# A change to a kernel

A Trainium2 kernel in raw Bass. Each change is traced through the code before it is run; then its result is given, and at the end why.

## The inputs

From the reference program:

~~~python
kernel_name = 'mk_flamingo_gated_d1_seqx_r4_7e499d'
~~~

The reference program's inputs, by name, type and shape:

~~~text
x: float32 [16, 128, 512]
ctx_2048: float32 [16, 128, 512]
g_xattn: float32 [1]
g_ffn: float32 [1]
L0_xattn_gamma: float32 []
L0_ffn_down_w: float32 [512, 256]
L0_ffn_down_b: float32 [256]
L0_ffn_up_w: float32 [256, 512]
L0_ffn_up_b: float32 [512]
L0_ffn_router_w: float32 [512, 8]
L0_ffn_router_b: float32 [8]
L0_ffn_shared_w1: float32 [256, 256]
L0_ffn_shared_b1: float32 [256]
L0_ffn_shared_w2: float32 [256, 256]
L0_ffn_shared_b2: float32 [256]
L0_ffn_core_w: float32 [512, 512]
L0_ffn_core_b: float32 [512]
L0_ffn_e0_w1: float32 [256, 256]
L0_ffn_e0_b1: float32 [256]
L0_ffn_e0_w2: float32 [256, 256]
L0_ffn_e0_b2: float32 [256]
L0_ffn_e1_w1: float32 [256, 512]
L0_ffn_e1_b1: float32 [512]
L0_ffn_e1_w2: float32 [512, 256]
L0_ffn_e1_b2: float32 [256]
L0_ffn_e2_w1: float32 [256, 768]
L0_ffn_e2_b1: float32 [768]
L0_ffn_e2_w2: float32 [768, 256]
L0_ffn_e2_b2: float32 [256]
L0_ffn_e3_w1: float32 [256, 1024]
L0_ffn_e3_b1: float32 [1024]
L0_ffn_e3_w2: float32 [1024, 256]
L0_ffn_e3_b2: float32 [256]
L0_ffn_e4_w1: float32 [256, 256]
L0_ffn_e4_b1: float32 [256]
L0_ffn_e4_w2: float32 [256, 256]
L0_ffn_e4_b2: float32 [256]
L0_ffn_e5_w1: float32 [256, 512]
L0_ffn_e5_b1: float32 [512]
L0_ffn_e5_w2: float32 [512, 256]
L0_ffn_e5_b2: float32 [256]
L0_ffn_e6_w1: float32 [256, 768]
L0_ffn_e6_b1: float32 [768]
L0_ffn_e6_w2: float32 [768, 256]
L0_ffn_e6_b2: float32 [256]
L0_ffn_e7_w1: float32 [256, 1024]
L0_ffn_e7_b1: float32 [1024]
L0_ffn_e7_w2: float32 [1024, 256]
L0_ffn_e7_b2: float32 [256]
~~~

## The kernel

This version passes the check below. Parts that the changes do not touch are left out, as marked.

~~~python
from contextlib import ExitStack
import numpy as np
import concourse.bass as bass
from concourse import mybir
F32 = mybir.dt.float32
F16 = mybir.dt.float16
U32 = mybir.dt.uint32
I32 = mybir.dt.int32
ALU = mybir.AluOpType
ACT = mybir.ActivationFunctionType
AX = mybir.AxisListType
P = 128
B, D, L = 16, 128, 512
NH, DH = 8, 16
QUADS = NH // 2
LB = L // P
# ... lines 17 to 19 left out
E = len(HID)
LAT = 256
# ... lines 22 to 24 left out
FIRST = [sum(TILES[:e]) for e in range(E + 1)]
# ... lines 26 to 29 left out
C_CORE = C_DOWN + LB * LAT
C_UP = C_CORE + LB * L
NCOL = C_UP + 2 * L
WCH = NCOL // B
# ... lines 34 to 37 left out
K_ID, K_M1, K_M2, K_ME, K_MO, K_PH, K_IOTA, K_COST, K_E = 0, 128, 256, 384, 385, 386, 388, 396, 428
NCONST = 460
G4 = 4
NG = B // G4
BLK = 256
ROWS = B * D
REGION = ROWS + BLK
DUMP = E * REGION
# ... lines 46 to 54 stand in the diff
    def __init__(self, sem, step=1):
        self.sem, self.step, self.value, self.at = sem, step, 0, {}
    def plan(self, *key, n=1):
        self.value += self.step * n
        self.at[key] = self.value
class Clock:
# ... lines 61 to 63 left out
    def wait(self, tally, *key, apart=False):
        if key not in tally.at:
            assert self.turn is None and key[0] < 0
            return
        v = tally.at[key]
        if self.turn is not None:
            later = (key[0] + self.period,) + key[1:]
            v = v + self.turn * (tally.at[later] - v)
            if apart or self.apart:
                v = self.eng.to_reg(v)
                self.eng.wait_ge(self.setup.sem, self.setup.value)
        self.eng.wait_ge(tally.sem, v)
# ... lines 76 to 96 left out
def half_columns(b1):
    cols = []
    for e in range(E):
        for s in range(HALVES[e]):
            both = np.zeros((P, 8), np.float32)
            n = min(4, TILES[e] - 4 * s)
            both[:, :n] = b1[e][:, 4 * s:4 * s + n]
            both[:, 4:4 + n] = 1
            cols.append(both)
    return cols
def constants():
# ... lines 108 to 116 stand in the diff
    c[:, K_IOTA:K_IOTA + E] = np.arange(E)
# ... lines 118 to 125 stand in the diff
    d[:, K2_ID:K2_ID + B] = 2 * (P * np.arange(B) + np.arange(P)[:, None])
    d[:, K2_DUMP:K2_DUMP + 2] = 2 * (ROWS + P * np.arange(2) + np.arange(P)[:, None])
    packed = [e + 8 * (HALVES[e] - 1) + 16 * HBASE[e] + 256 * FIRST[e] for e in range(E)]
    d[:, K2_PACK:K2_PACK + E] = np.diff([0] + packed)
    return c
def program(nc, x, ctx_kv, gx, gf, gamma, wall, bcol, b2, rw, rb, upb, coreb, const, ones, out):
    x1s = nc.dram_tensor("x1_rows", [B, P, L], F32, kind="Internal").ap()
    us = nc.dram_tensor("u_rows", [B, P, L], F32, kind="Internal").ap()
    sq = nc.dram_tensor("q_scratch", [B, P, PARTS, L], F16, kind="Internal").ap()
    sk = nc.dram_tensor("k_scratch", [B, P, PARTS, L], F16, kind="Internal").ap()
    sd = nc.dram_tensor("den_scratch", [B, 2, NH, L], F32, kind="Internal").ap()
    with ExitStack() as whole:
        ps = lambda n, s, c: c.enter_context(nc.psum_tensor(n, s, F32))
        sb = lambda n, s, d=F32, c=whole: c.enter_context(nc.sbuf_tensor(n, s, d))
        sem = lambda n: whole.enter_context(nc.semaphore(n))
# ... lines 141 to 143 left out
            "X": sb("X", [P, G4, L]), "XA": sb("XA", [P, G4, L]), "u": sb("u", [P, G4, L]),
# ... lines 145 to 164 left out
def attention(nc, c, keep, sb, ps, sem, x, ctx_kv, gx, gf, gamma, wall, const, ones, x1s, us, sq, sk, sd):
    cst, whi, wlo, gate = keep["cst"], keep["whi"], keep["wlo"], keep["gate"]
    ident = cst[:, K_ID:K_ID + P]
    A = lambda n, s, d=F32: sb(n, s, d, c)
    X, XA, u = keep["X"], keep["XA"], keep["u"]
# ... lines 170 to 175 left out
        own = [A(f"{n}{i}", [P, 2, QUADS // 2, L], F16) for n in ("QS", "KS")]
# ... lines 177 to 182 left out
    QS, KS, VT = zip(*pair)
# ... lines 184 to 199 left out
    T = lambda n, step=1: Tally(sem(n), step)
# ... lines 201 to 209 left out
    t_max, t_dve, t_pool = T("dve_max"), T("dve_small"), T("pool")
    t_cst.plan("all")
    STEPS, BEHIND = 8, 7
    def pe_jobs(w):
        jobs = []
        for s in range(STEPS):
            t, n = divmod(STEPS * w + s - BEHIND, STEPS)
            before, m = divmod(STEPS * w + s - BEHIND - 1, STEPS)
# ... lines 218 to 306 left out
    def sync(sp, tail):
        def stack(ck, b, g, side):
            scr, dst, stored = ((sq, QS[b % 2], t_sq), (sk, KS[b % 2], t_sk))[side]
            ck.wait(stored, b)
            ck.wait(t_ring, b - 2, "st", 4 * g + 3, 3)
            for a in range(2):
                src = scr[ck.index(b)].rearrange("(n a g d) r q -> g a (d r) n q", a=2, g=2, d=DH)[g, a]
# ... lines 314 to 328 left out
        def body(ck, w):
# ... lines 330 to 359 left out
            if b < B:
                for side in ((0, 1) if w < 0 else (1, 0)):
                    scr, hl, high, t_, last = ((sq, qhl, 0, t_sq, "ql"), (sk, khl, 1, t_sk, "kl"))[side]
# ... lines 363 to 401 left out
        over_windows(sp, body, tail, apart=True)
    def tensor(pe, tail):
# ... lines 404 to 408 left out
        def body(ck, w):
            if w < 0:
                return
            for kind, b, *rest in pe_jobs(w):
# ... lines 413 to 423 left out
                elif kind == "st":
                    s, j = rest
                    g, lb = s // 4, s % 4
# ... lines 427 to 435 left out
                elif kind == "pv":
                    s, half = rest
                    g, lb = s // 4, s % 4
# ... lines 439 to 457 left out
                else:
# ... lines 459 to 463 left out
                    for n in range(2):
                        lb = 2 * a + n
# ... lines 466 to 468 left out
    def scalar(act, tail):
# ... lines 470 to 481 left out
        def body(ck, w):
            if w < 0:
                return
            row = sums = None
            for kind, b, *rest in pe_jobs(w):
# ... lines 487 to 489 left out
                if kind == "pv":
                    s, half = rest
                    if s % 4 == 3 and half == 1:
                        sums = b, s
                    continue
                key = (b, kind, *rest)
                bank = ring[place[key] % 3]
                ck.wait(t_ring, *key)
                if kind == "st":
# ... lines 499 to 502 left out
                    if row:
                        max_row(ck, *row)
                        row = None
                    if sums:
                        value_sums(ck, *sums)
                        sums = None
                elif kind == "m":
# ... lines 510 to 512 left out
                    row = b, g
                    if w == 0:
                        max_row(ck, *row)
                        row = None
                else:
                    a, = rest
                    src = bank[:, 0:2 * P].rearrange("p (l j g d) -> p l g j d", l=2, g=2, d=DH)
# ... lines 520 to 568 left out
    def gpsimd(pool, tail):
# ... lines 570 to 572 left out
        def job(ck, b, what):
# ... lines 574 to 640 left out
            elif what == "wlo":
                ck.wait(t_pool, b, "whi")
                cols = bass.ds(ck.index(b) * WCH, WCH)
# ... lines 644 to 688 left out
    def scores_read(eng):
        eng.wait_ge(t_max.sem, t_max.value)
# ... lines 691 to 693 left out
def ffn(nc, c, keep, sb, ps, sem, ends, x1s, us, bcol, b2, rw, rb, upb, coreb, const, out):
    cst, whi, wlo, gate = keep["cst"], keep["whi"], keep["wlo"], keep["gate"]
    ident = cst[:, K_ID:K_ID + P]
    A = lambda n, s, d=F32: sb(n, s, d, c)
    X, XA, u = keep["X"], keep["XA"], keep["u"]
# ... lines 699 to 702 left out
    uh, ul = A("uh", [P, LB, L], F16), A("ul", [P, LB, L], F16)
    bc, b2s, rws, rbb, tb, lp, gb, zs, Z = (keep[n] for n in ("bc", "b2s", "rws", "rbb", "tb", "lp", "gb", "zs", "Z"))
    uf = A("uf", [P, LB, L])
    gbs = u[:, :, :].rearrange("p t q -> p (t q)").bitcast(F16)
    gbh, gbl = (gbs[:, k * NT * 32:(k + 1) * NT * 32].rearrange("p (n c) -> p n c", c=32) for k in range(2))
# ... lines 708 to 721 stand in the diff
    bcur = A("bcur", [P, 2, 8])
    meta = [A(f"meta{i}", [P, 2, META]) for i in range(4)]
    gcur, to = A("gcur", [P, 4, 2]), A("to", [P, 2, 2], U32)
    tmp = [v[:, :, :].rearrange("p k q -> p (k q)") for v in (uh, ul)]
# ... lines 726 to 732 stand in the diff
    rows = [A(f"rows{i}", [P, ROW // 2])[:, :].bitcast(F16) for i in range(2)]
    guh, gul = A("guh", [P, LB, L], F16), A("gul", [P, LB, L], F16)
    XB = A("XB", [P, G4, L])
    ysb = [A(f"ysb{i}", [P, 2, LAT]) for i in range(2)]
    acc = A("acc", [P, B, LAT])
# ... lines 738 to 740 left out
    sa = [y[:, :, :].rearrange("p a c -> p (a c)") for y in ysb]
# ... lines 742 to 753 left out
    Y = [ps(f"Y{i}", [P, G4, LAT], c) for i in range(2)]
    EH = [ps(f"EH{i}", [P, 2, L], c) for i in range(2)]
    H = [EH[i // 2][:, i % 2, :] for i in range(4)]
    N = [Y[i // 2][:, 2 * (i % 2):2 * (i % 2) + 2, :].rearrange("p t q -> p (t q)") for i in range(4)]
    RT = [Y[1][:, 2 * i:2 * i + 2, :].rearrange("p t q -> p (t q)").bitcast(F16) for i in range(2)]
    EY = [Y[1][:, 2 * i:2 * i + 2, :] for i in range(2)]
    T = lambda n, step=1: Tally(sem(n), step)
# ... lines 761 to 765 left out
    t_pe, t_act, t_dve, t_pool = T("f_pe"), T("f_act"), T("f_dve"), T("f_pool")
    t_sc = [T(f"scatter_out{i}", 16) for i in range(G4)]
    t_zr = T("zero_rows", 16)
# ... lines 769 to 775 left out
    R_ = lambda names: [("r", n) for n in names]
    route_a = [f"max{t}" for t in range(G4)] + [f"idx{t}" for t in range(G4)] + ["ef", "m1", "m2", "ms", "cs", "ca"]
    route_p = ["psum", "prcp", "q2", "p2s", "dz"]
    route_b = ["rk", "p1", "p2", "sl", "su"]
    route_c = ["e1", "g1", "g2", "G1", "G2", "Gi", "G"]
    tables = ["nf", "nz", "ni", "nb", "H", "c1", "c2", "c3", "ex", "dx", "A", "M1", "r1", "M2", "r2", "pki", "D", "valid",
              "e", "h", "t", "f", "b", "sub", "ro0", "ro1", "ro2", "ro", "wo0", "wo", "bo0", "bo"]
    four = lambda name: [(name, k) for k in range(4)]
    def seq(engine, r):
        cur = lambda ops: [(r, *o) for o in ops if r < NG]
# ... lines 786 to 822 stand in the diff
    for name, tally in ENGINES:
        for o in [o for r in BODIES for o in seq(name, r)]:
            if o[1] != "sc":
                tally.plan(*o)
    for r in range(NG):
# ... lines 828 to 846 left out
    bank = lambda *o: N[early[o]] if o in early else H[place[o] % 4]
# ... lines 848 to 898 left out
    t_z, t_zd, t_zp = T("f_z"), T("f_zd"), T("f_zp")
    def wait(eng, tally, *key):
        tally, key = moved.get((tally, key), (tally, key))
        if key in tally.at:
            eng.wait_ge(tally.sem, tally.at[key])
        else:
            assert key[0] in (-1, NG) or key[0] == "C" and key[1] < 0, key
    def sync(sp):
# ... lines 907 to 937 left out
        def rest():
# ... lines 939 to 943 left out
            def sums(r):
                wait(sp, t_act, r, "acc", 1)
                sp.dma_start(by_token[:, G4 * r:G4 * r + G4, 0, :], acc[:, G4 * r:G4 * r + G4, :]).then_inc(t_as.sem, 16)
            blocks = lambda d: d.rearrange("(a p) c -> p a c", p=P)
            def fillers():
                wait(sp, t_dve, NG - 1, "r", "nz")
                for e in range(E):
                    v = sp.value_load(nz[0:1, e:e + 1], min_val=e * REGION, max_val=e * REGION + ROWS)
                    sp.dma_start(blocks(gsc[bass.ds(v, BLK), :]), blank).then_inc(t_zr.sem, 16)
            for r in range(NG - 1):
                if r >= 1:
                    load_x(r + 1)
                if r == NG - 2:
                    sp.wait_ge(t_zd.sem, 11)
                    sp.dma_start(blocks(gsc[DUMP:DUMP + BLK, :]), blank).then_inc(t_zr.sem, 16)
                if r == 1:
                    sp.wait_ge(t_zd.sem, 9)
# ... lines 961 to 963 left out
                for t in range(G4):
                    if r == 0 and t == 1:
                        load_x(1)
                    if r == NG - 2 and t == 1:
# ... lines 968 to 981 stand in the diff
                if j >= 4:
                    sp.wait_ge(t_gc.sem, t_gc.at[j - 4,])
                    sp.wait_ge(t_to.sem, t_to.at[j - 4,])
# ... lines 985 to 990 stand in the diff
            wait(sp, t_pe, NG - 1, "a", 1)
            xloads = C_ORDER[4:12]
            for j in range(NJ - 3):
                load(j + 3)
# ... lines 995 to 999 left out
            for s in range(2):
                sp.wait_ge(t_ad[s].sem, t_ad[s].value)
# ... lines 1002 to 1015 left out
    def tensor(pe):
        def three(dst, wc, mh, ml, first, last, swap=False, skip=False):
            for n, (a, b) in enumerate(((whi, mh), (wlo, mh), (whi, ml))):
                l, r = (b, a[:, wc]) if swap else (a[:, wc], b)
                m = pe.matmul(dst, l, r, start=first and n == 0, stop=last and n == 2, skip_group_check=skip)
            return m
# ... lines 1022 to 1031 left out
        def read_out(q, name, i):
            if True:
                if name == "lt":
                    wait(pe, t_dve, q, "r", "lred")
                elif name == "core":
                    wait(pe, t_dve, q, "core", i)
                elif name in ("rk", "tot"):
# ... lines 1039 to 1044 stand in the diff
            if (r, name, i) in place:
                bank_free((r, name, i))
                dst = bank(r, name, i)
            elif (r, name, i) in early:
                dst = bank(r, name, i)
                if name != "uT":
                    wait(pe, t_act, 0, "uT", early[0, name, i])
# ... lines 1052 to 1056 left out
            elif name == "lg":
                for k in range(LB):
                    wait(pe, t_act, r, "uT", k)
                    m = pe.matmul(dst[32 * k:32 * k + 32, :], rws[:, k, :], uf[:, k, :], start=True, stop=True)
            elif name == "lt":
                wait(pe, t_act, r, "lg", 0)
                for t in range(G4):
                    m = pe.transpose(dst[:, t * P:t * P + P], lp[:, t * P:t * P + P], ident)
            elif name == "h":
                for k in range(LB):
                    if i == 0:
                        wait(pe, t_act, r, "uh", k)
# ... lines 1069 to 1074 stand in the diff
                        wait(pe, t_pool, r, "gh", k)
                        wait(pe, t_dve, r, "gl", k)
                for k in range(2):
                    c0 = C_W1 + (FIRST[E] + i) * LAT + k * P
                    m = three(dst, slice(c0, c0 + P), gh[:, k, :], gl[:, k, :], k == 0, k == 1)
            elif name == "rt":
                for k in range(2 if i == 0 else 0):
                    wait(pe, t_pool, r, "gh", k)
                    wait(pe, t_dve, r, "gl", k)
                if i >= 2:
                    wait(pe, t_act, r, "row", i - 2)
                elif r >= 1:
                    wait(pe, t_act, r - 1, "row", i + 2)
                for n, g_ in enumerate((gh, gl)):
                    for k in range(2):
                        c0 = (2 * n + k) * P
                        m = pe.transpose(RT[i % 2][:, c0:c0 + P], g_[:, k, i * P:i * P + P], ident16)
            elif name == "rk":
                wait(pe, t_dve, r, "r", "ms")
# ... lines 1094 to 1098 left out
                m = pe.matmul(dst[:, 0:G4 * E].rearrange("p (t e) -> p t e", e=E), everyone,
                              carry[:, r, :].unsqueeze(1).broadcast_to([P, G4, E]), start=False, stop=True, skip_group_check=True)
            elif name == "tot":
                wait(pe, t_dve, r, "r", "ca")
                m = pe.matmul(dst[:, 0:E], everyone, carry[:, NG, :], start=True, stop=True)
# ... lines 1104 to 1126 stand in the diff
        def core(r, i, dst):
            for k in range(LB):
                if i == 0:
                    wait(pe, t_act, r, "guh", k)
                    wait(pe, t_dve, r, "gul", k)
                c0, cols = C_CORE + k * L, slice(i * P, i * P + P)
                m = three(dst, slice(c0, c0 + L), guh[:, k, cols], gul[:, k, cols], k == 0, k == LB - 1, swap=True)
            return m
        def hidden(j, v):
            wait(pe, t_gt[j % 4], j)
            g = gT[j % 4]
            for n in range(2):
                if j >= 2:
                    wait(pe, t_act, "E", j - 2, n)
# ... lines 1141 to 1143 left out
                for s in range(2):
                    tile = 2 * n + s
                    dst = EH[j % 2][:, n, s * BLK:(s + 1) * BLK]
# ... lines 1147 to 1150 left out
        def output(j, v):
# ... lines 1152 to 1156 left out
            for n in range(2):
                wait(pe, t_ah, "E", j, n)
                wait(pe, t_dve, "E", j, n)
                for s in range(2):
                    tile = 2 * n + s
                    wc = bass.ds(v + (C_W2 + tile * LAT), LAT)
                    for a in range(2):
                        cols = slice(a * P, a * P + P)
# ... lines 1165 to 1172 left out
        def logits_0():
            pe.wait_ge(t_in.sem, t_in.value)
            do(0, "lg", 0)
        def rest():
            ends["products"](pe)
            do(0, "h", 1)
            pe.wait_ge(t_z.sem, 3)
            bias_products(0, NT).then_inc(t_z.sem, 1)
            for o in seq("pe", 0):
                if o in early:
                    continue
# ... lines 1184 to 1190 stand in the diff
                    pe.matmul(Y[0][:, 2, :], cst[:, K_M2:K_M2 + P], b2s[:, :], start=False, stop=True).then_inc(t_z.sem, 1)
# ... lines 1192 to 1198 stand in the diff
                if j < NJ:
                    at[j] = pe.value_load(wo[0:1, j:j + 1], min_val=0, max_val=(NT - 4) * LAT)
                    hidden(j, at[j])
                if j >= 1:
                    output(j - 1, at[j - 1])
            for n in range(2):
                wait(pe, t_act, "E", NJ - 1, n)
                wait(pe, t_act, "E", NJ - 2, n)
            for i in range(G4):
                core(NG - 1, i, H[i]).then_inc(t_pe.sem, 1)
            for kind, n in C_STEPS:
                if kind == TURN:
                    wait(pe, sum_of(n), "C", n, "sum")
# ... lines 1212 to 1216 left out
                else:
# ... lines 1218 to 1221 left out
                    for k in range(2):
                        c0 = C_UP + k * L
# ... lines 1224 to 1228 left out
    def scalar(act):
        def do(r, name, i):
            if (r, name, i) in place or (r, name, i) in early:
                src = bank(r, name, i)
# ... lines 1233 to 1252 left out
            elif name == "gu":
                wait(act, t_dve, r, "ul", i)
                wait(act, t_pe, r, "lg", 0)
                wait(act, t_act, r, "uT", i)
                m = act.activation(uf[:, i, :], uf[:, i, :], ACT.Gelu)
            elif name == "guh":
                wait(act, t_act, r, "gu", i)
                wait(act, t_pe, r - 1, "core", G4 - 1)
                m = act.copy(guh[:, i, :], uf[:, i, :])
            elif name == "row":
                wait(act, t_pe, r, "rt", i)
                wait(act, t_sc[i], r - 1, i)
# ... lines 1265 to 1267 left out
            elif name == "pexp":
                wait(act, t_dve, r, "r", "lcl")
                m = act.activation(pe_[:, :, :], lg[:, :, :], ACT.Exp)
            elif name == "e2":
                wait(act, t_dve, r, "r", "dz")
                m = act.activation(red[:, 4, :], red[:, 3, :], ACT.Exp)
# ... lines 1274 to 1285 stand in the diff
                    wait(act, t_sc[2], r, 2)
                    wait(act, t_sc[3], r, 3)
                if r == 0 and i == 1:
                    ends["merged"](act)
                m = act.copy(acc[:, G4 * r + 2 * i:G4 * r + 2 * i + 2, :], Y[0][:, 2 * i:2 * i + 2, :])
            m.then_inc(t_act.sem, 1)
        def columns(j):
            v = act.value_load(bo[0:1, j:j + 1], min_val=0, max_val=8 * (sum(HALVES) - 1))
            if j >= 2:
                wait(act, t_act, "E", j - 2, 1)
            act.copy(bcur[:, j % 2, :], tabs[:, bass.ds(v, 8)]).then_inc(t_bc.sem, 1)
        def gates(j):
# ... lines 1298 to 1301 left out
            act.copy(gcur[:, j % 4, :].unsqueeze(2), meta[j % 4][:, :, bass.ds(v, 1)]).then_inc(t_gc.sem, 1)
        def rest():
            do(0, "e2", 0)
            ends["products"](act)
            for r in BODIES:
                for o in seq("act", r):
                    if r == 0 and o[1] in ("pexp", "e2"):
                        continue
                    if o == (0, "a", 0):
                        ends["sums"](act)
                    do(*o)
# ... lines 1313 to 1321 stand in the diff
            columns(0)
            for j in range(NJ):
                for n in range(2):
                    wait(act, t_pe, "E", j, "h", n)
# ... lines 1326 to 1333 left out
                    m.then_inc(t_act.sem, 1)
                    if j >= 2:
                        wait(act, t_pe, "E", j - 2, "y")
                    wait(act, t_act, "E", j, n)
                    act.copy(ah[j % 2][:, 2 * n:2 * n + 2, :], af[j % 2][:, 2 * n:2 * n + 2, :]).then_inc(t_ah.sem, 1)
# ... lines 1339 to 1342 left out
            for n in range(B):
                wait(act, t_pe, "C", n, TURN)
                wait(act, t_pe, "C", n - 8, FIN)
                act.copy(piece(oh, n), token(n)).then_inc(t_act.sem, 1)
        def biases():
            act.wait_ge(t_in.sem, t_in.value)
            act.activation(gb[:, :], bc[:, 0:NT], ACT.Gelu).then_inc(t_z.sem, 1)
        def exponents_0():
            ends["early"](act)
            do(0, "pexp", 1)
        return {"biases": biases, (B, "sums"): exponents_0}, rest
    def vector(dve):
        wide = lambda v: v.unsqueeze(2).broadcast_to([P, G4, E])
        R = lambda n: red[:, n, :]
# ... lines 1357 to 1362 stand in the diff
            if what == "lred":
                wait(dve, t_pe, r, "lt", 0)
                src = bank(r, "lt", 0).rearrange("p (t k c) -> p t c k", t=G4, k=LB)
                return dve.tensor_reduce(lg[:, :, :], src[:, :, 0:E, :], AX.X, ALU.add)
            if what == "lb":
# ... lines 1368 to 1378 left out
            if what[:3] == "max":
                own("lcl")
                t = int(what[3:])
                return dve.max(t8[:, t, :], lg[:, t, :])
            if what[:3] == "idx":
                own("max" + what[3:])
                t = int(what[3:])
# ... lines 1386 to 1392 stand in the diff
            if what == "prcp":
                own("psum")
                return dve.reciprocal(R(2), R(1))
            if what == "q2":
                return dve.tensor_tensor(pp[:, :, :], pe_[:, :, :], m2[:, :, :], ALU.mult)
            if what == "p2s":
                own("q2")
                return dve.tensor_reduce(R(5), pp[:, :, :], AX.X, ALU.add)
            if what == "dz":
                own("p2s")
                return dve.scalar_tensor_tensor(out=R(3), in0=R(5), scalar=-1.0, in1=R(2), op0=ALU.add, op1=ALU.mult)
# ... lines 1404 to 1410 stand in the diff
                return dve.tensor_tensor(ms[:, :, :], m1[:, :, :], m2[:, :, :], ALU.add)
            if what == "cs":
                own("ms")
                return dve.tensor_reduce(csum[:, :], ms[:, :, :].rearrange("p t e -> p e t"), AX.X, ALU.add)
            if what == "ca":
                own("cs")
                return dve.tensor_tensor(carry[:, r + 1, :], carry[:, r, :], csum[:, :], ALU.add)
            if what == "rk":
                wait(dve, t_pe, r, "rk", 0)
                return dve.tensor_tensor(rk[:, :, :], bank(r, "rk", 0)[:, 0:G4 * E].rearrange("p (t e) -> p t e", e=E),
# ... lines 1421 to 1447 stand in the diff
                return dve.tensor_copy(Gp[:, :, META - 1], cs2[:, K2_ID + G4 * r:K2_ID + G4 * r + G4])
            if what == "G":
# ... lines 1450 to 1456 stand in the diff
            if what == "nz":
                own("nf")
                return dve.tensor_tensor(nz[:, :], nf[:, :], k2(K2_BASE), ALU.add)
            if what == "ni":
# ... lines 1461 to 1551 left out
        def do(r, name, i):
            if name == "uf":
                wait(dve, t_pe, 0, "uT", i)
                m = dve.tensor_copy(uf[:, i, :], bank(0, "uT", i))
            elif name == "lpc":
                dve.wait_ge(t_zp.sem, 1)
                wait(dve, t_pe, 0, "lg", 0)
                m = dve.tensor_copy(lp[:, :], bank(0, "lg", 0))
            elif name == "ul":
                wait(dve, t_act, r, "uT", i)
                wait(dve, t_act, r, "uh", i)
                wait(dve, t_pe, r - 1, "h", 1)
                m = dve.tensor_tensor(ul[:, i, :], uf[:, i, :], uh[:, i, :], ALU.subtract)
            elif name == "gl":
                wait(dve, t_act, r, "h", i)
                wait(dve, t_pool, r, "gh", i)
                m = dve.tensor_tensor(gl[:, i, :], gf_[:, i, :], gh[:, i, :], ALU.subtract)
            elif name == "gul":
                wait(dve, t_act, r, "guh", i)
# ... lines 1571 to 1578 stand in the diff
                wait(dve, t_dve, r, "r", "G")
                wait(dve, t_dve, r, "r", "Gi")
                wait(dve, t_sc[i], r - 1, i)
                m = dve.tensor_copy(row_of(r, i).bitcast(F32)[:, LAT:LAT + META], Gp[:, i, 0:META])
            elif name == "core":
                wait(dve, t_pe, r, "core", i)
                wait(dve, t_xx[r % 2], r)
                src = bank(r, "core", i) if (r, "core", i) in place else H[i]
                m = dve.scalar_tensor_tensor(out=xb[r][:, i, :], in0=src, scalar=gate[:, 4:5],
                                             in1=xb[r][:, i, :], op0=ALU.mult, op1=ALU.add)
            elif name == "r":
                m = route(r, i)
            m.then_inc(t_dve.sem, 1)
        def constant_terms():
            dve.wait_ge(t_z.sem, 1)
# ... lines 1594 to 1596 left out
            m.then_inc(t_z.sem, 1)
            dve.wait_ge(t_z.sem, 2)
# ... lines 1599 to 1601 left out
            m.then_inc(t_z.sem, 1)
        ops_0 = seq("dve", 0)
        upto = lambda o: ops_0.index(o) + 1
        def set_up():
# ... lines 1606 to 1608 left out
                do(*o)
            dve.memset(gbh[:, :, :], 0.0).then_inc(t_zd.sem, 1)
            dve.memset(gbl[:, :, :], 0.0).then_inc(t_zd.sem, 1)
            dve.wait_ge(t_in.sem, t_in.value)
            dve.tensor_tensor(rbb[:, :, :], rbb[:, :, :], cst[:, K_COST:K_COST + G4 * E].rearrange("p (t e) -> p t e", t=G4),
# ... lines 1614 to 1620 stand in the diff
            do(0, "lpc", 0)
        def select_0():
            for o in ops_0[LB + 1:upto((0, "r", "dz"))]:
                do(*o)
# ... lines 1625 to 1627 left out
                do(*o)
        def rest():
            ends["products"](dve)
            dve.memset(hc[:, :, :], 0.0).then_inc(t_zd.sem, 1)
            dve.wait_ge(t_zd.sem, 8)
# ... lines 1633 to 1639 stand in the diff
                    dve.memset(blank, 0.0).then_inc(t_zd.sem, 1)
# ... lines 1641 to 1649 stand in the diff
                        wait(dve, t_ah, "E", j, n)
                        if j >= 2:
                            wait(dve, t_pe, "E", j - 2, "y")
                        dve.tensor_tensor(al[j % 2][:, 2 * n:2 * n + 2, :], af[j % 2][:, 2 * n:2 * n + 2, :],
                                          ah[j % 2][:, 2 * n:2 * n + 2, :], ALU.subtract).then_inc(t_dve.sem, 1)
# ... lines 1655 to 1660 left out
            def token_sum(n):
                wait(dve, t_al[n % 8], "C", n)
                dve.tensor_tensor(*summands(n), ALU.add).then_inc(t_sum.sem, 1)
            token_sum(0)
            for kind, n in C_STEPS:
                if kind == TURN:
                    if n + 1 < G4:
                        token_sum(n + 1)
                    wait(dve, t_act, "C", n, "oh")
                    dve.tensor_tensor(piece(ol, n), token(n), piece(oh, n), ALU.subtract).then_inc(t_dve.sem, 1)
# ... lines 1671 to 1673 left out
                dst = XB[:, t - 12, :] if t >= 12 else where[t][0]
# ... lines 1675 to 1688 left out
    def gpsimd(pool):
        cast = lambda dst, src, by=1.0: pool.tensor_scalar(dst, src, by, 1.0, ALU.mult, ALU.mult)
        def do(r, name, i):
            if name == "sc":
                wait(pool, t_dve, r, "meta", i)
                wait(pool, t_act, r, "row", i)
                wait(pool, t_dve, r, "r", "su")
                for k in range(2):
                    pool.indirect_dma_start(out=gsc[:, :], out_offset=bass.IndirectOffsetOnAxis(ap=slots[:, r, k, i:i + 1], axis=0),
                                            in_=row_of(r, i).bitcast(F32), in_offset=None).then_inc(t_sc[i].sem, 16)
                return
            if name == "uhp":
                wait(pool, t_dve, 0, "uf", i)
                m = cast(uh[:, i, :], uf[:, i, :])
            elif name == "gh":
                wait(pool, t_act, r, "h", i)
                wait(pool, t_pe, r - 1, "rt", G4 - 1)
                m = cast(gh[:, i, :], gf_[:, i, :])
            m.then_inc(t_pool.sem, 1)
# ... lines 1708 to 1724 left out
        def rest():
# ... lines 1726 to 1731 left out
            def add(j):
# ... lines 1733 to 1768 left out
~~~

## The check

Each version is built for the chip and then run in the instruction-level simulator with its race detector on. The run must end, and the outputs must be finite and agree with the reference within bounds. A version can fail by a data race, a semaphore race, a deadlock, NaN or inf, wrong values, a read of memory that it has not written, or a refusal by the build. The simulator fills memory that was never written with NaN and refuses most reads of bytes that still belong to an earlier tile. The race detector takes semaphore waits and drains, with what follows from them, as order. Queue order serves between TensorE's matmuls and transposes, except in the row-tile case below; on another engine it does not order a compute instruction's write after an earlier compute instruction's read, whatever the distance. It also counts as data races, when nothing orders them, two engines on one PSUM bank and 32-partition quadrant, reads included; two matmuls from different row tiles of one tiling mode into one bank and quadrant; and two Pool instructions in which different Q7 cores both read or both write the same 16 partitions, the cores being counted from each operand's start partition. A wait on an engine's compute instruction covers its earlier compute instructions. Most reads of SBUF or PSUM bytes last written under another tensor's name are refused, padding included.

## Change 1, to the kernel above

~~~diff
--- before.py
+++ after.py
@@ -46,9 +46,10 @@
 HALVES = [1 if t <= 4 else 2 for t in TILES[:E]]
 HBASE = [sum(HALVES[:e]) for e in range(E)]
 NJ = (2 * ROWS // BLK + E - 1) * 2 - HALVES.count(1)
-K2_LT, K2_ONE, K2_J, K2_H, K2_BASE, K2_PACK = 0, 128, 256, 320, 328, 336
-K2_ID, K2_DUMP = 344, 360
-NCONST2 = 362
+K2_LT, K2_ONE, K2_J, K2_H, K2_BASE, K2_PACK = 0, 64, 128, 192, 200, 208
+K2_ID, K2_DUMP = 216, 232
+NCONST2 = 234
+STACK = 3
 META = 16
 ROW = 2 * LAT + 2 * META
 class Tally:
@@ -108,9 +109,11 @@
     c = np.zeros((P, NCONST + NCONST2), np.float32)
     c[:, K_ID:K_ID + P] = np.eye(P)
     for q in range(4):
-        c[32 * q:32 * q + E, K_M1:K_M1 + E] = 1 - np.eye(E)
-    c[0:E, K_M2:K_M2 + E] = 1
-    c[E, K_M2 + E] = 0.1
+        for k in range(STACK):
+            c[32 * q:32 * q + E, K_M1 + 32 * k:K_M1 + 32 * k + E] = 1 - np.eye(E)
+    for k in range(STACK):
+        c[0:E, K_M2 + 32 * k:K_M2 + 32 * k + E] = 1
+        c[E, K_M2 + 32 * k + E] = 0.1
     even = (np.arange(P) % 32) < DH
     c[:, K_ME], c[:, K_MO] = even, ~even
     c[:, K_PH] = -0.5
@@ -118,8 +121,9 @@
     c[:, K_COST:K_COST + 4 * E] = np.tile(np.float32(COST_LAMBDA) * np.array([2 * LAT * h for h in HID], np.float32), 4)
     c[:, K_E:K_E + 4 * E] = np.e
     d = c[:, NCONST:]
-    d[:, K2_LT:K2_LT + P] = np.arange(P)[:, None] < np.arange(P)[None, :]
-    d[:, K2_ONE:K2_ONE + P] = 1
+    low = np.arange(P)[:, None] < np.arange(P)[None, :]
+    d[:, K2_LT:K2_LT + P // 2] = low.astype(np.float16).view(np.float32)
+    d[:, K2_ONE:K2_ONE + P // 2] = np.ones((P, P), np.float16).view(np.float32)
     d[:, K2_J:K2_J + NJ] = np.arange(NJ)
     d[:, K2_H:K2_H + E] = HALVES
     d[:, K2_BASE:K2_BASE + E] = REGION * np.arange(E)
@@ -708,14 +712,15 @@
     gf_, gh, gl = A("gf", [P, 2, L]), A("gh", [P, 2, L], F16), A("gl", [P, 2, L], F16)
     lg, pe_, pp, t8, t8i = A("lg", [P, G4, E]), A("pexp", [P, G4, E]), A("pp", [P, G4, E]), A("top", [P, G4, 8]), A("topi", [P, G4, 8], U32)
     red = A("red", [P, 8, G4])
-    ef, m1, m2 = A("ef", [P, NG, 2, G4]), A("m1", [P, G4, E]), A("m2", [P, G4, E])
-    Gp, ident16 = A("Gp", [P, G4, 32]), A("id16", [P, P], F16)[:, :]
-    ms, csum, carry = A("msum", [P, G4, E]), A("csum", [P, E]), A("carry", [P, NG + 1, E])
-    Ga, Gb = A("Ga", [P, G4, E]), A("Gb", [P, G4, E])
-    cs2, tabs, GT = A("cst2", [P, NCONST2]), A("tabs", [P, 8 * sum(HALVES)]), A("GT", [32, L])
-    lower, everyone = cs2[:, K2_LT:K2_LT + P], cs2[:, K2_ONE:K2_ONE + P]
-    rk, pk, slf = A("rk", [P, G4, E]), A("pk", [P, 2, G4, E]), A("slf", [P, NG, 2, G4])
-    slots, gat = A("slots", [P, NG, 2, G4], U32), A("gat", [P, NG, 2, G4])
+    ef, m1, m2 = A("ef", [P, 2, G4]), A("m1", [P, G4, E]), A("m2", [P, G4, E])
+    Gp, ident16 = A("Gp", [P, G4, 32 * STACK]), A("id16", [P, P], F16)[:, :]
+    ms, csum, carry = A("msum", [P, G4, E], F16), A("csum", [P, E]), A("carry", [P, NG + 1, E], F16)
+    cs2, tabs, GT = A("cst2", [P, NCONST2]), A("tabs", [P, 8 * sum(HALVES)]), [A(f"GT{i}", [32 * STACK, L], F16) for i in range(2)]
+    Zs = Z[:, :].bitcast(F16)[0:32 * STACK, 0:LAT]
+    lower, everyone = (cs2[:, n:n + P // 2].bitcast(F16) for n in (K2_LT, K2_ONE))
+    rk, pk, slf = A("rk", [P, G4, E]), A("pk", [P, 2, G4, E]), A("slf", [P, 2, G4])
+    Ga, Gb = pk[:, 0], pk[:, 1]
+    slots, gat = A("slots", [P, NG, 2, G4], U32), A("gat", [P, 2, G4])
     nf, nz, ni, nb = A("nf", [P, E]), A("nz", [P, E], I32), A("ni", [P, E], I32), A("nb", [P, E], I32)
     hc = A("hc", [P, 4, 16])
     ro, wo, bo, eo = (A(n, [P, NJ], I32) for n in ("ro", "wo", "bo", "eo"))
@@ -726,7 +731,6 @@
     wide_, wide2 = (v.bitcast(F32)[:, 0:NJ * E].rearrange("p (j e) -> p j e", e=E) for v in tmp)
     tr = tmp[0].bitcast(F32)[:, NJ * E:NJ * (E + 3)].rearrange("p (n j) -> p n j", n=3)
     ti = tmp[1].bitcast(I32)[:, NJ * E:NJ * (E + 6)].rearrange("p (n j) -> p n j", n=6)
-    sah_of = lambda r, i: sah[i] if i or r else lp[:, :].bitcast(F16)[:, 0:L]
     row_of = lambda r, i: rows[i] if i < 2 or r else firsts[i - 2]
     sah = [b2s[:, :].bitcast(F16), A("sah1", [P, L], F16)[:, :]]
     sal = [A(f"sal{i}", [P, L], F16)[:, :] for i in range(2)]
@@ -786,37 +790,34 @@
         old = lambda ops: [(r - 1, *o) for o in ops if r > 0]
         if r == 0:
             return [(0, *o) for o in {
-                "pe": four("uT") + [("lg", 0), ("lt", 0), ("h", 0), ("h", 1), ("rk", 0)] + four("rt") + [("a", 0), ("a", 1), ("gt", 0)],
-                "act": [("pexp", 1), ("e2", 0), ("h", 0), ("h", 1)] + four("gu") + four("guh") + four("row") +
-                       [("a", 0), ("sah", 0), ("a", 1), ("sah", 1), ("gt", 0)],
+                "pe": four("uT") + [("lg", 0), ("lt", 0), ("h", 0), ("h", 1), ("rk", 0)] + four("rt") + [("gt", 0)],
+                "act": [("pexp", 1), ("e2", 0), ("h", 0), ("h", 1)] + four("gu") + four("guh") + four("row") + [("gt", 0)],
                 "dve": four("uf") + [("lpc", 0)] + four("ul") + R_(["lred", "lb", "lmx", "lsub", "lcl"] + route_a + route_p) +
-                       [("gl", 0), ("gl", 1)] + R_(route_c) + four("meta") + R_(route_b) + four("gul") + [("sal", 0), ("sal", 1)],
+                       [("gl", 0), ("gl", 1)] + R_(route_c) + four("meta") + R_(route_b) + four("gul") + [("gtl", 0)],
                 "pool": four("uhp") + [("gh", 0), ("gh", 1)] + four("sc"),
             }[engine]]
         last = r == NG - 1
-        shared = cur([("a", 0), ("a", 1)])
+        older = lambda ops: [(r - 2, *o) for o in ops if r > 1]
         if engine == "pe":
-            ahead = cur(four("uT")) + old([("y", 0), ("core", 0)]) + cur([("lg", 0), ("h", 0), ("lt", 0), ("h", 1), ("rk", 0)]) + \
-                (cur([("tot", 0)]) if last else []) + old([("core", 1)]) + cur(four("rt")) + old([("core", 2)])
+            ahead = cur(four("uT")) + older([("y", 1)]) + old([("a", 0), ("a", 1)]) + \
+                cur([("lg", 0), ("lt", 0), ("h", 0), ("h", 1), ("rk", 0)] + ([("tot", 0)] if last else [])) + \
+                old([("y", 0), ("core", 0)]) + cur(four("rt") + [("gt", 0)]) + old([("core", 1), ("core", 2)])
             if last:
-                return ahead + shared + old([("y", 1), ("core", 3)]) + cur([("gt", 0), ("y", 0), ("y", 1)])
-            return ahead + old([("core", 3), ("y", 1)]) + shared + cur([("gt", 0)])
+                return ahead + old([("y", 1)]) + cur([("a", 0), ("a", 1)]) + old([("core", 3)]) + cur([("y", 0), ("y", 1)])
+            return ahead + old([("core", 3)])
         if engine == "act":
-            ahead = cur([(n, k) for k in range(LB) for n in ("uT", "uh")] + [("lg", 0), ("h", 0), ("h", 1), ("pexp", 1), ("e2", 0)]) + \
-                cur(four("row") + four("gu"))
-            shared = cur([("a", 0), ("sah", 0), ("a", 1), ("sah", 1)])
-            before = old([("acc", 0), ("acc", 1)])
+            ahead = cur([(n, k) for k in range(LB) for n in ("uT", "uh")]) + old([("a", 0), ("sah", 0)]) + cur([("lg", 0)]) + \
+                old([("a", 1), ("sah", 1)]) + older([("acc", 0), ("acc", 1)]) + cur([("h", 0), ("h", 1), ("pexp", 1), ("e2", 0)]) + \
+                cur(four("row") + [("gt", 0)] + four("gu"))
             if last:
-                return ahead + shared + before + cur([("gt", 0)] + four("guh") + [("acc", 0), ("acc", 1)])
-            return ahead + cur(four("guh")) + before + shared + cur([("gt", 0)])
+                return ahead + old([("acc", 0), ("acc", 1)]) + cur([("a", 0), ("sah", 0), ("a", 1), ("sah", 1)] + four("guh") + [("acc", 0), ("acc", 1)])
+            return ahead + cur(four("guh"))
         if engine == "dve":
-            ahead = cur(four("ul")) + old([("core", 0)]) + cur(R_(["lred", "lb", "lmx", "lsub", "lcl"] + route_a) + [("gl", 0)]) + \
-                cur(R_(route_b) + [("gl", 1)]) + (cur(R_(tables[:2])) if last else []) + cur(R_(route_p + route_c) + four("meta")) + \
-                old([("core", 1)]) + (cur(R_(tables[2:])) if last else []) + old([("core", 2)])
-            low = cur([("sal", 0), ("sal", 1)])
-            if last:
-                return ahead + low + old([("core", 3)]) + cur(four("gul"))
-            return ahead + old([("core", 3)]) + cur(four("gul")) + low
+            ahead = cur(four("ul")) + old([("sal", 0)]) + cur(R_(["lred", "lb", "lmx", "lsub", "lcl"] + route_a) + [("gl", 0)]) + \
+                old([("sal", 1)]) + cur(R_(route_b) + [("gl", 1)]) + (cur(R_(tables[:2])) if last else []) + \
+                cur(R_(route_p + route_c) + four("meta")) + old([("core", 0)]) + cur([("gtl", 0)]) + old([("core", 1)]) + \
+                (cur(R_(tables[2:])) if last else []) + old([("core", 2)])
+            return ahead + (cur([("sal", 0), ("sal", 1)]) if last else []) + old([("core", 3)]) + cur(four("gul"))
         return cur([("gh", 0), ("gh", 1)] + four("sc"))
     ENGINES = (("pe", t_pe), ("act", t_act), ("dve", t_dve), ("pool", t_pool))
     BODIES = range(NG)
@@ -968,14 +969,18 @@
                         fillers()
                     wait(sp, t_dve, r, "core", t)
                     sp.dma_start(xbs[r * G4 + t], xb[r][:, t, :]).then_inc(t_xs.sem, 16)
-                sums(r)
+                if r < NG - 2:
+                    sums(r)
             wait(sp, t_dve, NG - 1, "r", "ro")
-            for i in range(G4):
-                sp.wait_ge(t_sc[i].sem, t_sc[i].value)
-            sp.wait_ge(t_zr.sem, 16 * (E + 1))
             wait(sp, t_pe, NG - 1, "uT", LB - 1)
+            def all_rows_out():
+                for i in range(G4):
+                    sp.wait_ge(t_sc[i].sem, t_sc[i].value)
+                sp.wait_ge(t_zr.sem, 16 * (E + 1))
             def load(j):
                 at = sp.value_load(ro[0:1, j:j + 1], min_val=0, max_val=DUMP)
+                if j == 0:
+                    all_rows_out()
                 if j >= 4:
                     wait(sp, t_pe, "E", j - 4, "h", 1)
                 sp.dma_start_transpose(gT[j % 4], gsc[bass.ds(at, BLK), 0:LAT].bitcast(F16)).then_inc(t_gt[j % 4].sem, 16)
@@ -985,6 +990,7 @@
                 sp.dma_start(meta[j % 4][:, :, :], blocks(gsc[bass.ds(at, BLK), LAT:LAT + META])).then_inc(t_mt[j % 4].sem, 16)
             for j in range(3):
                 load(j)
+            sums(NG - 2)
             sums(NG - 1)
             sp.wait_ge(t_xs.sem, t_xs.value)
             wait(sp, t_dve, NG - 1, "gul", LB - 1)
@@ -1039,6 +1045,8 @@
                     wait(pe, t_dve, q, "r", "rk" if name == "rk" else "nf")
                 elif name == "uT":
                     wait(pe, t_act, q, "uh", i)
+                elif name == "gt":
+                    wait(pe, t_dve, q, "gtl", 0)
                 else:
                     wait(pe, t_act, q, name, i)
         def do(r, name, i):
@@ -1069,6 +1077,8 @@
                         wait(pe, t_dve, r, "ul", k)
                     c0 = C_DOWN + k * LAT + i * P
                     m = three(dst, slice(c0, c0 + P), uh[:, k, :], ul[:, k, :], k == 0, k == LB - 1)
+                    if r and i == 0 and k == 1:
+                        do(r, "lt", 0)
             elif name == "a":
                 if i == 0:
                     for k in range(2):
@@ -1104,23 +1114,23 @@
             elif name == "gt":
                 wait(pe, t_dve, r, "r", "G")
                 for t in range(G4):
-                    m = pe.transpose(dst[0:32, t * P:t * P + P], Gp[:, t, :], ident)
+                    m = pe.transpose(dst[0:32 * STACK, t * P:t * P + P], Gp[:, t, :], ident)
             elif name == "y":
                 if i == 0:
                     if r == 0:
-                        pe.wait_ge(t_z.sem, 7)
+                        pe.wait_ge(t_z.sem, 8)
                     wait(pe, t_act, r - 1, "acc", 1)
                 else:
-                    wait(pe, t_act, r, "gt", 0)
+                    wait(pe, t_dve, r, "gtl", 0)
                 wait(pe, t_pool, r, "sah", i)
                 wait(pe, t_dve, r, "sal", i)
                 for t in range(G4):
                     dst = Y[0][:, t, :]
                     c0 = C_W2 + (FIRST[E] + i) * LAT
                     cols = slice(t * P, t * P + P)
-                    m = three(dst, slice(c0, c0 + LAT), sah_of(r, i)[:, cols], sal[i][:, cols], i == 0 and t % 2 == 0, False, swap=True, skip=True)
+                    m = three(dst, slice(c0, c0 + LAT), sah[i][:, cols], sal[i][:, cols], i == 0 and t % 2 == 0, False, swap=True, skip=True)
                     if i == 1:
-                        m = pe.matmul(dst, GT[:, t * P:t * P + P], Z[0:32, :], start=False, stop=True, skip_group_check=True)
+                        m = pe.matmul(dst, GT[r % 2][:, t * P:t * P + P], Zs, start=False, stop=True, skip_group_check=True)
             elif name == "core":
                 m = core(r, i, dst)
             m.then_inc(t_pe.sem, 1)
@@ -1184,7 +1194,7 @@
                 if o[1] == "rk":
                     pe.wait_ge(t_in2.sem, t_in2.value)
                     pe.wait_ge(t_zd.sem, 6)
-                if o[1:] == ("a", 1):
+                if o[1:] == ("gt", 0):
                     pe.wait_ge(t_z.sem, 5)
                     wait(pe, t_dve, 0, "r", "lred")
                     pe.matmul(Y[0][:, 2, :], cst[:, K_M1:K_M1 + P], zs[:, :], start=True, stop=False)
@@ -1192,7 +1202,8 @@
                 do(*o)
             for r in BODIES[1:]:
                 for o in seq("pe", r):
-                    do(*o)
+                    if o[1] != "lt":
+                        do(*o)
             wait(pe, t_dve, NG - 1, "r", "wo")
             at = {}
             for j in range(NJ + 1):
@@ -1274,12 +1285,13 @@
             elif name == "sah":
                 wait(act, t_act, r, "a", i)
                 wait(act, t_pe, r - 1, "y", i)
-                if r == 1 and i == 0:
+                if r == 0 and i == 0:
                     act.wait_ge(t_z.sem, 6)
-                m = act.mul(sah_of(r, i), sa[i], 0.1)
+                m = act.mul(sah[i], sa[i], 0.1)
             elif name == "gt":
-                wait(act, t_pe, r - 1, "y", 1)
-                m = act.copy(GT[:, :], src[0:32, :])
+                if r >= 2:
+                    wait(act, t_pe, r - 2, "y", 1)
+                m = act.copy(GT[r % 2][:, :], src[0:32 * STACK, :])
             elif name == "acc":
                 wait(act, t_pe, r, "y", 1)
                 if r == NG - 1 and i == 0:
@@ -1313,9 +1325,9 @@
                     if o == (0, "guh", 3):
                         act.wait_ge(t_z.sem, 4)
                         act.copy(zs[:, :], Y[0][:, 0, :]).then_inc(t_z.sem, 1)
-                    elif o == (0, "a", 1):
+                    elif o == (0, "row", 3):
                         act.wait_ge(t_z.sem, 6)
-                        act.copy(Z[:, :], Y[0][:, 2, :]).then_inc(t_z.sem, 1)
+                        act.copy(Zs, Y[0][0:32 * STACK, 2, :]).then_inc(t_z.sem, 1)
             wait(act, t_dve, NG - 1, "r", "bo")
             act.wait_ge(t_in2.sem, t_in2.value)
             act.wait_ge(t_xs.sem, t_xs.value)
@@ -1357,6 +1369,7 @@
         iota = cst[:, K_IOTA:K_IOTA + E].unsqueeze(1).broadcast_to([P, G4, E])
         per_j = lambda v: v.unsqueeze(1).broadcast_to([P, NJ, E])
         jota = cs2[:, K2_J:K2_J + NJ]
+        copies = Gp[:, :, :].rearrange("p t (k c) -> p t k c", k=STACK)
         k2 = lambda n: cs2[:, n:n + E]
         def route(r, what):
             own = lambda n: wait(dve, t_dve, r, "r", n)
@@ -1386,7 +1399,7 @@
                 return dve.max_index(t8i[:, t, :], t8[:, t, :], lg[:, t, :])
             if what == "ef":
                 own("idx3")
-                return dve.tensor_copy(ef[:, r, :, :], t8i[:, :, 0:2].rearrange("p t n -> p n t"))
+                return dve.tensor_copy(ef[:, :, :], t8i[:, :, 0:2].rearrange("p t n -> p n t"))
             if what == "psum":
                 wait(dve, t_pool, r, "pexp", 1)
                 return dve.tensor_reduce(R(1), pe_[:, :, :], AX.X, ALU.add)
@@ -1404,7 +1417,7 @@
             if what in ("m1", "m2"):
                 own("ef")
                 n = int(what[1]) - 1
-                return dve.tensor_tensor((m1, m2)[n][:, :, :], iota, wide(ef[:, r, n, :]), ALU.is_equal)
+                return dve.tensor_tensor((m1, m2)[n][:, :, :], iota, wide(ef[:, n, :]), ALU.is_equal)
             if what == "ms":
                 own("m2")
                 wait(dve, t_pe, r - 1, "rk", 0)
@@ -1421,27 +1434,31 @@
                                          k2(K2_BASE).unsqueeze(1).broadcast_to([P, G4, E]), ALU.add)
             if what in ("p1", "p2"):
                 own("rk")
+                if r == 0:
+                    own("G")
                 n = int(what[1]) - 1
                 return dve.tensor_tensor(pk[:, n, :, :], rk[:, :, :], (m1, m2)[n][:, :, :], ALU.mult)
             if what == "sl":
                 own("p2")
-                return dve.tensor_reduce(slf[:, r, :, :], pk[:, :, :, :], AX.X, ALU.add)
+                return dve.tensor_reduce(slf[:, :, :], pk[:, :, :, :], AX.X, ALU.add)
             if what == "su":
                 own("sl")
-                return dve.tensor_copy(slots[:, r, :, :], slf[:, r, :, :])
+                return dve.tensor_copy(slots[:, r, :, :], slf[:, :, :])
             if what == "e1":
                 wait(dve, t_pool, r, "e2", 0)
                 return dve.tensor_scalar(R(5), R(4), 1.0, None, ALU.add)
             if what == "g1":
                 own("e1")
-                return dve.reciprocal(gat[:, r, 0, :], R(5))
+                return dve.reciprocal(gat[:, 0, :], R(5))
             if what == "g2":
                 own("g1")
-                return dve.tensor_tensor(gat[:, r, 1, :], R(4), gat[:, r, 0, :], ALU.mult)
+                return dve.tensor_tensor(gat[:, 1, :], R(4), gat[:, 0, :], ALU.mult)
             if what in ("G1", "G2"):
                 n = int(what[1]) - 1
                 own("g2")
-                return dve.tensor_tensor((Ga, Gb)[n][:, :, :], (m1, m2)[n][:, :, :], wide(gat[:, r, n, :]), ALU.mult)
+                if r:
+                    own("sl")
+                return dve.tensor_tensor((Ga, Gb)[n], (m1, m2)[n][:, :, :], wide(gat[:, n, :]), ALU.mult)
             if what == "Gi":
                 wait(dve, t_pe, r - 1, "gt", 0)
                 wait(dve, t_dve, r - 1, "meta", G4 - 1)
@@ -1450,7 +1467,8 @@
                 own("G2")
                 wait(dve, t_pe, r - 1, "gt", 0)
                 wait(dve, t_dve, r - 1, "meta", G4 - 1)
-                return dve.tensor_tensor(Gp[:, :, 0:E], Ga[:, :, :], Gb[:, :, :], ALU.add)
+                ga, gb_ = (v.unsqueeze(2).broadcast_to([P, G4, STACK, E]) for v in (Ga, Gb))
+                return dve.tensor_tensor(copies[:, :, :, 0:E], ga, gb_, ALU.add)
             if what == "nf":
                 wait(dve, t_pe, r, "tot", 0)
                 return dve.tensor_copy(nf[:, :], bank(r, "tot", 0)[:, 0:E])
@@ -1571,8 +1589,12 @@
                 m = dve.tensor_tensor(gul[:, i, :], uf[:, i, :], guh[:, i, :], ALU.subtract)
             elif name == "sal":
                 wait(dve, t_pool, r, "sah", i)
-                m = dve.scalar_tensor_tensor(out=sal[i], in0=sa[i], scalar=0.1, in1=sah_of(r, i),
+                m = dve.scalar_tensor_tensor(out=sal[i], in0=sa[i], scalar=0.1, in1=sah[i],
                                              op0=ALU.mult, op1=ALU.subtract)
+            elif name == "gtl":
+                wait(dve, t_act, r, "gt", 0)
+                low = GT[r % 2][32:64, :]
+                m = dve.tensor_tensor(low, bank(r, "gt", 0)[32:64, :], low, ALU.subtract)
             elif name == "meta":
                 if r == 1 and i == 2:
                     ends["last"](dve)
@@ -1614,7 +1636,7 @@
                               ALU.subtract).then_inc(t_zd.sem, 1)
             dve.memset(Gp[:, :, :], 0.0).then_inc(t_zd.sem, 1)
             dve.wait_ge(t_zd.sem, 4)
-            dve.memset(Gp[:, :, E:E + 1], 1.0).then_inc(t_zd.sem, 1)
+            dve.memset(copies[:, :, :, E:E + 1], 1.0).then_inc(t_zd.sem, 1)
             dve.tensor_copy(ident16, ident).then_inc(t_zd.sem, 1)
             dve.memset(carry[:, 0, :], 0.0).then_inc(t_zd.sem, 1)
             dve.wait_ge(t_zd.sem, 7)
@@ -1633,7 +1655,6 @@
             dve.wait_ge(t_in2.sem, t_in2.value)
             for r in BODIES:
                 if r == 1:
-                    dve.wait_ge(t_z.sem, 7)
                     dve.memset(zrow, 0.0).then_inc(t_zd.sem, 1)
                 if r == NG - 1:
                     wait(dve, t_pe, 2, "uT", LB - 1)
@@ -1641,9 +1662,12 @@
                     dve.wait_ge(t_zd.sem, 10)
                     dve.tensor_copy(blank[:, :, LAT + META - 1], cs2[:, K2_DUMP:K2_DUMP + 2]).then_inc(t_zd.sem, 1)
                 for o in (ops_0[upto((0, "gl", 1)):] if r == 0 else seq("dve", r)):
-                    if o == (0, "sal", 0):
+                    do(*o)
+                    if o == (1, "ul", LB - 1):
                         ends["late"]["vector"]()
-                    do(*o)
+                    if o == (0, "gtl", 0):
+                        dve.wait_ge(t_z.sem, 7)
+                        dve.tensor_tensor(Zs[64:96, :], Y[0][64:96, 2, :], Zs[64:96, :], ALU.subtract).then_inc(t_z.sem, 1)
             for j in range(NJ + 1):
                 if j < NJ:
                     for n in range(2):
~~~

### Trace

**Step 1. Hunks in order.**
- Constants: K2 offsets shrink, NCONST2 becomes 234, STACK = 3. K_M1 and K_M2 get three copies at 32-column steps. K2_LT and K2_ONE hold fp16 pairs.
- Allocations: ef, slf, gat lose their NG axis; Gp is 96 wide per token; ms and carry are F16; GT is two F16 [96, 512] tensors; Zs is an F16 view of Z; Ga and Gb alias pk.
- sah_of goes; sah[0] lies on b2s in every round.
- seq: a, sah, sal move one body later, y(·,1) and acc two bodies later; gt moves earlier; gtl is new on Vector.
- sync: sums(2) moves behind three loads; the scatter waits sit inside load(0).
- tensor: lt is issued inside h 0; gt reads out through gtl; y uses GT[r % 2] and Zs; t_z 8.
- scalar: sah and gt waits, the Zs copy after row 3.
- vector: pk waits, G writes three copies, gtl, the Zs low part, and the place of ends["late"].

**Step 2. Constant layout.** J occupies 128..191, H 192, BASE 200, PACK 208, ID 216..231, DUMP 232..233. All fit in 234. `low...astype(np.float16).view(np.float32)` gives 64 words. A pair (true, false) would be a subnormal fp32, but `arange[:, None] < arange[None, :]` is false then true along a row, so only 0, 0x3C000000 and 0x3C003C00 occur. The bits survive.

**Step 3. Space.** Bytes per partition: Gp +1024, GT 2 × 1024 against 2048, cs2 −512, Ga and Gb −256, ef, slf and gat −96 each, ms −64, carry −80. The net is about −176, so there is no growth to sum.

**Step 4. Rank arithmetic in F16.** ms holds 0 or 1 and carry holds at most 16 per partition, both exact. `lower`, `everyone`, ms and carry are all F16, so each matmul has matching operands, and sums are fp32 in PSUM. csum stays F32, so the reduction has no narrow output.

**Step 5. Three-part product.** GT rows 0..31 are fp16(G), rows 32..63 become G − fp16(G), rows 64..95 are fp16(G). Zs rows 0..31 and 32..63 are high, and 64..95 become low. The product is GhZh + GlZh + GhZl. Does column 15, the token id, leak? Ids are at most 4094, finite in fp16, and M1 and M2 both have zero in that column, so Z row 15 is zero. Columns between E and 31 of the other copies come from the Gp memset. Row E holds 1.0 through `copies[:, :, :, E:E + 1]`. The values are right.

**Step 6. Legality.** The transpose takes [128, 96] to `dst[0:96]`. gtl starts at partition 32 on all operands, with one PSUM input; the Zs subtraction starts at 64, with one PSUM input. G uses [P, 4, 3, 8], three free dimensions under the partition one. The y matmul has K = 96 from partition 0, which needs the full row tile like its K = 128 neighbours, with fp16 on both sides.

**Step 7. t_z by hand.** biases 1, Vector 2 and 3, bias_products 4, zs copy 5 after guh 3. PE waits 5 before (0,gt,0) and signals 6. ScalarE, after row 3, waits 6, writes Zs and signals 7. Vector issues gtl, waits 7 and signals 8. y(0,0) waits 8. Could row 3 need gt? It needs rt 3, which PE issues before waiting on 5, so no cycle. Vector's read of `Y[0][64:96, 2, :]` follows ScalarE's at 7 and precedes y(0,0) at 8, so the bank has one user at a time.
The removed wait before the zrow memset is covered: Vector already passed 7 in body 0. sah(0,0) overwrites b2s after 6, once the K_M2 matmul has read it.

**Step 8. GT, Gp and the gt bank.** gtl waits for ScalarE's gt, and the next bank occupant waits for gtl. ScalarE's gt(2) waits for y(0,1), which itself waited for gtl(0). G(r) waits for PE gt(r − 1). No unordered pair appears.

**Step 9. Vector scratch reuse.** Queue order does not order a later write after a read here. ef(r) follows `own("idx3")`, whose count covers m1, m2 of r − 1. slf follows p2, gat follows e1. For r ≥ 1, G1 waits sl and g2. For r = 0, p1 waits G. p1(r + 1) waits rk(r + 1), later than G(r). Each reuse is covered by a count.

**Step 10. lt inside h.** t_pe plans lg, lt, h 0. The call at k = 1 increments for lt before h 0 ends, and the loop skips lt for r ≥ 1. Its wait is ScalarE lg, which follows uh and a(r − 1, 0), both already fed by PE. Neighbouring ring places give different banks. Counts match.

**Step 11. gh and gl.** Pool's gh(r) waits only rt(r − 1, 3) and ScalarE h(r). Is a(r − 1) still reading gh? PE issues a(r − 1) before h(r), and TensorE matmuls complete in program order, so h(r)'s count covers a(r − 1).

**Step 12. Ring in body 1.** Order: uT ×4, a(0,0), a(0,1), lg, lt, h0, h1, rk, core(0,0), gt, core 1, 2, 3. By four places: h0 needs ScalarE a(0,0), h1 needs a(0,1), core(0,0) needs lred, gt needs h0, core 2 needs rk, core 3 needs Vector core(0,0). Each reader is issued on inputs already produced. Body 3 adds tot: core(2,2) needs nf, a(3,0) needs core(2,0), a(3,1) needs gtl(3), core(2,3) needs core(2,1). Vector issues gtl(3), core 1, tables, core 2, sal, core 3, so it closes.

**Step 13. Y[0] between y 0 and y 1.** The group opened by y(r, 0) stays open across uT of a later body. uT, a, lg and core use ring banks for r ≥ 1, and RT uses Y[1]. y(r, 0) waits acc(r − 1, 1), issued earlier in the same ScalarE body. For r = 3, acc(2) precedes a(3) and y(2,1) precedes y(3,0). sah(r, 1) waits y(r − 1, 1), also earlier on PE.

**Step 14. sync.** sums(0) and sums(1) stay in the loop. sums(1) now waits for acc(1,1) in ScalarE body 3, which needs uT(3). Is group 3's u load queued before it? Lines 939 to 943 are left out, so this cannot be settled. Loads 0..2 no longer follow acc(2,1); they still wait uT(3), ro and all scatters, and load 3 waits a(3,1). Where gT lies is left out.

**Step 15. ends hooks.** sums fires at (0,a,0), now in body 1; late follows ul(1,3), which needs only uh(1,3), issued before sums. merged moves to ScalarE body 2, while last stays at meta(1,2). If last needed merged there would be a cycle; those bodies are left out, and nothing printed shows it.

**Step 16. Weighing.** No fault is found in the printed lines. Hidden risks are a deadlock through sums(1) or merged, then a race on gT. The riskiest visible access is Vector's read of Y[0] for the Zs low part, closed by `pe.wait_ge(t_z.sem, 8)`. The forecast is that the version passes.

Verdict before the run: it passes the check (chance of passing: 75 in 100).

### Result

The version passed the check. It also gave the right result on a Trainium2 chip.

## Why change 1 passed

A near version produced NaN or inf:

~~~text
NonfiniteError: lp has 257 nan elements, 0.39215087890625%
~~~

From that version to this one:

~~~diff
--- before.py
+++ after.py
@@ -732,5 +732,4 @@
     tr = tmp[0].bitcast(F32)[:, NJ * E:NJ * (E + 3)].rearrange("p (n j) -> p n j", n=3)
     ti = tmp[1].bitcast(I32)[:, NJ * E:NJ * (E + 6)].rearrange("p (n j) -> p n j", n=6)
-    sah_of = lambda r, i: sah[i] if i or r else lp[:, :].bitcast(F16)[:, 0:L]
     row_of = lambda r, i: rows[i] if i < 2 or r else firsts[i - 2]
     sah = [b2s[:, :].bitcast(F16), A("sah1", [P, L], F16)[:, :]]
@@ -1130,5 +1129,5 @@
                     c0 = C_W2 + (FIRST[E] + i) * LAT
                     cols = slice(t * P, t * P + P)
-                    m = three(dst, slice(c0, c0 + LAT), sah_of(r, i)[:, cols], sal[i][:, cols], i == 0 and t % 2 == 0, False, swap=True, skip=True)
+                    m = three(dst, slice(c0, c0 + LAT), sah[i][:, cols], sal[i][:, cols], i == 0 and t % 2 == 0, False, swap=True, skip=True)
                     if i == 1:
                         m = pe.matmul(dst, GT[r % 2][:, t * P:t * P + P], Zs, start=False, stop=True, skip_group_check=True)
@@ -1287,7 +1286,7 @@
                 wait(act, t_act, r, "a", i)
                 wait(act, t_pe, r - 1, "y", i)
-                if r == 1 and i == 0:
+                if r == 0 and i == 0:
                     act.wait_ge(t_z.sem, 6)
-                m = act.mul(sah_of(r, i), sa[i], 0.1)
+                m = act.mul(sah[i], sa[i], 0.1)
             elif name == "gt":
                 if r >= 2:
@@ -1591,5 +1590,5 @@
             elif name == "sal":
                 wait(dve, t_pool, r, "sah", i)
-                m = dve.scalar_tensor_tensor(out=sal[i], in0=sa[i], scalar=0.1, in1=sah_of(r, i),
+                m = dve.scalar_tensor_tensor(out=sal[i], in0=sa[i], scalar=0.1, in1=sah[i],
                                              op0=ALU.mult, op1=ALU.subtract)
             elif name == "gtl":
~~~

The change moves `a`, `sah` and `sal` of round 0 into body 1 and `y` 0 behind `lg` and `lt` of round 1. The near version still kept `sah` of (0, 0) in `lp[:, :].bitcast(F16)[:, 0:L]`. `lt` transposes `lp`, so the logits of round 1 go there too. ScalarE issues `sah` 0, then `lg` of round 1, and only later does TensorE issue `y` (0, 0), which would read fp32 logits as halves. In the old order `y` (0, 0) stood before `lg` of round 1 on TensorE.

The message fits. 257 is 0.392% of 65536 = 128 × 512, the shape of that view. If 8 of every 32 logit rows are nonzero (likely; the padding is left out), 32 partitions × 256 low halves are nearly random bits, and about 1 in 32 has all exponent bits set: about 256. Which reader stopped, `y` or `sal`, is not named; likely `sal`, which reads the whole 128 × 512 view, where `y` reads 128 columns at a time.

This version writes `m = act.mul(sah[i], sa[i], 0.1)`, with `sah[0]` on `b2s`. That is safe because `if r == 0 and i == 0:` now guards `act.wait_ge(t_z.sem, 6)`, which follows the matmul that reads `b2s`. The lifetime rule comes from the code.

The trace in hindsight. The forecast was right. Step 7 closes the new home: `sah(0,0) overwrites b2s after 6`, after the matmul's last read. But no step follows `lp`, the buffer that the near version broke; Step 1 only records "sah_of goes", and Step 16 names the read of Y[0] as riskiest instead. So the reasons cover half of the real risk. Step 1 has one false phrase: `y(·,1)` and `acc` of rounds 0 and 1 ran one body after their own before and run two bodies after it now, so they move one body later, not two, and those of round 2 stay in body 3; the later steps use the right bodies. Recounted: −176 bytes in Step 3, ids up to 4094 in Step 5, the ring distances in Step 12. Steps 14 and 15 rest on left-out lines; the pass settles their doubts about `sums(1)`, gT, `merged` and `last` for this version.

To carry over. When a software pipeline delays a producer and its reader by a body, list every write to a borrowed buffer between them in the new order, and move the one-time wait that frees the replacement buffer to its new first write.
